# A change to a kernel

A Trainium2 kernel in raw Bass. Each change is traced through the code before it is run; then its result is given, and at the end why.

## The inputs

From the reference program:

~~~python
kernel_name = 'mk_conv_preact_d4_conv_nchw128_r2_f963cf'
~~~

The reference program's inputs, by name, type and shape:

~~~text
x: float32 [16, 64, 64, 64]
L0_conv_experts: float32 [4, 64, 64, 3, 3]
L0_conv_bias: float32 [4, 64]
L0_conv_w1: float32 [32, 64]
L0_conv_b1: float32 [32]
L0_conv_w2: float32 [4, 32]
L0_conv_b2: float32 [4]
L1_conv_w_d: float32 [64, 64, 9]
L1_conv_b_d: float32 [64]
L1_conv_w_u: float32 [64, 64, 9]
L1_conv_b_u: float32 [64]
L1_conv_w_r: float32 [64, 64, 9]
L1_conv_b_r: float32 [64]
L1_conv_w_l: float32 [64, 64, 9]
L1_conv_b_l: float32 [64]
L2_conv_qk_w: float32 [128, 64]
L2_conv_qk_b: float32 [128]
L2_conv_lepe_w: float32 [64, 1, 3, 3]
L2_conv_lepe_b: float32 [64]
L3_conv_w_d: float32 [64, 64, 9]
L3_conv_b_d: float32 [64]
L3_conv_w_u: float32 [64, 64, 9]
L3_conv_b_u: float32 [64]
L3_conv_w_r: float32 [64, 64, 9]
L3_conv_b_r: float32 [64]
L3_conv_w_l: float32 [64, 64, 9]
L3_conv_b_l: float32 [64]
~~~

## The kernel

This version passes the check below. Parts that the changes do not touch are left out, as marked.

~~~python
from contextlib import ExitStack
import concourse.bass as bass
from concourse import mybir
P = 128
B, C, H, W = 16, 64, 64, 64
HALF = 64
J = 32
GROUPS = 32
KTAPS = 9
NBLK = 5
NB = B // 2
PADJ = 2
STEPS = 63
# ... lines 14 to 19 left out
def semaphores(nc, ctx, tag):
    taken = []
    def sem(name):
        taken.append(nc.alloc_semaphore(name=f"{tag}_{name}"))
        return taken[-1]
    def clear():
        nc.clear_and_free_semaphores(taken)
# ... lines 27 to 172 stand in the diff
CH = 4
CB = J // CH
WP = W + 2
KE = 4
HID = 32
# ... lines 178 to 182 left out
class Chain:
    def __init__(self, eng, sem):
        self.eng, self.sem, self.count, self.offset = eng, sem, 0, 0
    def step(self, instruction):
        instruction.then_inc(self.sem, 1)
        self.count += 1
        self.eng.wait_ge(self.sem, self.offset + self.count)
    def carry(self, pause):
        self.eng.tensor_tensor(pause, pause, pause, ALU.mult).then_inc(self.sem, 1)
# ... lines 192 to 205 left out
def newton_rsqrt(eng, chain, out, guess, half_var, one_half, tmp, ready):
    for i in range(3):
# ... lines 208 to 210 left out
        if i < 2:
            chain.step(eng.tensor_tensor(guess, guess, tmp, ALU.mult))
    eng.tensor_tensor(out, guess, tmp, ALU.mult).then_inc(ready, 1)
def rsqrt_guess(nc, chain, guess, half, var):
    chain.step(nc.vector.tensor_scalar(half.bitcast(I32), var.bitcast(I32), 1, None, ALU.logical_shift_right))
    chain.step(nc.vector.tensor_scalar(var, var, 0.5, None, ALU.mult))
    return nc.vector.tensor_scalar(guess.bitcast(I32), half.bitcast(I32), -1.0, float(0x5f3759df), ALU.mult, ALU.add)
def dyn_conv(nc, ctx, S, x_in, x1_out, experts, bias_k, w1, b1, w2, b2, group_avg):
    def sb(name, shape, dt=F32):
# ... lines 220 to 226 stand in the diff
    w_mix = sb("w_mix", [P, 2 * 3, P])
    w_hi = sb("w_hi", [P, 2 * 3, P], F32R)
    w_lo = sb("w_lo", [P, 2 * 3, P], F32R)
    avg = sb("avg", [P, P])
    ones = sb("ones", [HID, P])
    w1s = sb("w1s", [P, HID])
    zeros = sb("zeros", [P, W])
# ... lines 234 to 246 left out
    conv = [ctx.enter_context(nc.psum_tensor(f"dc_conv{u}", [P, 512], F32)) for u in range(2)]
# ... lines 248 to 253 left out
    xn_ready, hi_ready, lo_ready = sem("xn_ready"), sem("hi_ready"), sem("lo_ready")
    conv_done, evac_done, w_ready = sem("conv_done"), sem("evac_done"), sem("w_ready")
    me_ready, group_done, var_ready = sem("me_ready"), sem("group_done"), sem("var_ready")
    rstd_ready, affine_ready, gmean_ready = sem("rstd_ready"), sem("affine_ready"), sem("gmean_ready")
    hid_done, h_ready, w2h_ready = sem("hid_done"), sem("h_ready"), sem("w2h_ready")
    logit_done, logit_ready, prob_ready = sem("logit_done"), sem("logit_ready"), sem("prob_ready")
    dve_step, pool_step = sem("dve_step"), sem("pool_step")
    RES, INP, BOTH = slice(0, 1), slice(1, 2), slice(0, 2)
    def chunk(t, q):
# ... lines 263 to 269 stand in the diff
        return INP if isinstance(n, int) and n == 0 else RES if isinstance(n, int) and n == B - 1 else BOTH
    def walk(eng, sample, chain=None, per_turn=0):
        sample(0, 0)
        sample(0, 1)
        with eng.Fori(0, TURNS) as t:
# ... lines 275 to 282 left out
    with nc.Block() as block:
        @block.sync
        def _(sp):
            def load(n, u):
                for half in range(2):
                    sp.dma_start(raw[u][half * HALF:(half + 1) * HALF, :, :],
                                 x_in[bass.ds(n, 1), :, :, half, :].rearrange("a c i w -> (a c) i w")
                                 ).then_inc(raw_in[u], 16)
            def store(n, u):
                sp.wait_ge(evac_done, n * CH + CH)
                sp.dma_start(x1_out[bass.ds(n, 1), :, :].rearrange("a p f -> (a p) f"),
                             raw[u][:, :, :].rearrange("p i w -> p (i w)")).then_inc(x1_stored, 16)
            for n in range(PER):
                load(n, n)
            with sp.Fori(0, B // PER - 1) as t:
                for u in range(PER):
                    n = t * PER + u
                    store(n, u)
                    sp.wait_ge(x1_stored, n * 16 + 16)
                    sp.wait_ge(s_done, n * 4 + 4)
                    load(n + PER, u)
            for n in range(B - PER, B):
                store(n, n % PER)
            sp.wait_ge(x1_stored, 16 * B)
        @block.gpsimd
        def _(pool):
            pool.dma_start(avg[:, :], group_avg).then_inc(consts_in, 16)
            for half in range(2):
                pool.dma_start(w1s[half * HALF:(half + 1) * HALF, :], w1).then_inc(consts_in, 16)
                pool.dma_start(bks[half * HALF:(half + 1) * HALF, :], bias_k).then_inc(consts_in, 16)
            pool.dma_start(b1s, b1.rearrange("(c a) -> c a", a=1)).then_inc(consts_in, 16)
            pool.dma_start(w2s, w2).then_inc(consts_in, 16)
            pool.dma_start(b2s, b2.rearrange("(a k) -> a k", a=1).to_broadcast([P, KE])).then_inc(consts_in, 16)
            chain = Chain(pool, pool_step)
            def rstd(r, parity, c):
                pool.wait_ge(var_ready, r + 1)
                newton_rsqrt(nc.gpsimd, chain, affine[parity][:, 0, c], guess[:, c], var[:, c], three_halves[:, c], sq_pool[:, c], rstd_ready)
# ... lines 320 to 326 stand in the diff
                low(n, 0)
                low(n, 1)
                rstd(n + 1, k % 2, cols(n))
                low(n, 2)
                low(n, 3)
            pool.wait_ge(set_up, 7)
            rstd(0, 1, INP)
            walk(pool, sample, chain, PER * NEWTON_STEPS)
            rstd(B + 1, 0, RES)
        @block.scalar
        def _(act):
            act.wait_ge(ex_zeroed, 1)
            for m, pi, po, kh in ((0, 0, 0, 1), (0, 0, 1, 0), (0, 1, 0, 2), (0, 1, 1, 1), (1, 0, 1, 2), (1, 1, 0, 0)):
                for k in range(KE):
                    act.dma_start(ex[pi * HALF:(pi + 1) * HALF, k, 3 * m:3 * m + 3, po * C:(po + 1) * C],
                                   experts[:, k, kh, :, :]).then_inc(ex_in, 16)
            def normalise(t, k, q):
                n, u, x = t * PER + k, q % 2, raw[k % PER]
                scale, shift = affine[(k + 1) % 2][:, 0, INP], affine[(k + 1) % 2][:, 1, INP]
                ev, od = slice(0, HALF), slice(HALF, P)
                act.wait_ge(affine_ready, n + 1)
                wait_from(act, lo_ready, n * CH + (q - 1))
# ... lines 349 to 360 stand in the diff
                nc.scalar.activation(h, hid_ps, ACT.Relu, bias=b1s, scale=0.5).then_inc(h_ready, 1)
            def exps(m):
                act.wait_ge(logit_ready, m + 1)
                nc.scalar.activation(prob, logit, ACT.Exp, accum_out=total).then_inc(prob_ready, 1)
            def to_slot(n, u, parity, round_):
                act.wait_ge(affine_ready, round_ + 1)
                for pw in range(2):
                    dst, src, scale, shift = slot_move(n, u, parity, 1, pw)
                    nc.scalar.activation(dst, src, ACT.Identity, bias=shift, scale=scale).then_inc(s_done, 1)
            def sample(t, k):
                n = t * PER + k
                first, last = isinstance(n, int) and n == 0, isinstance(n, int) and n == B - 1
# ... lines 373 to 390 left out
        def _(pe):
# ... lines 392 to 400 left out
            def products_high(n, q, m):
                g, u = n * CH + q, q % 2
                if m == 0:
                    pe.wait_ge(hi_ready, g + 1)
                    wait_from(pe, evac_done, g - 1)
                    if q == 0:
                        pe.wait_ge(w_ready, n + 1)
# ... lines 408 to 411 left out
            def products_low(n, q):
                g, u = n * CH + q, q % 2
                pe.wait_ge(lo_ready, g + 1)
# ... lines 415 to 418 left out
                mm.then_inc(conv_done, 1)
# ... lines 420 to 447 left out
        def _(dve):
# ... lines 449 to 458 left out
            def squares(c):
                chain.step(nc.vector.tensor_tensor(sq[:, c], mv[:, c, 0], mv[:, c, 0], ALU.mult))
                nc.vector.tensor_copy(me[:, c, 0], mv[:, c, 0])
                nc.vector.tensor_tensor(me[:, c, 1], sq[:, c], mv[:, c, 1], ALU.add).then_inc(me_ready, 1)
# ... lines 463 to 469 left out
            def group_affine(r, parity, c):
                dve.wait_ge(rstd_ready, r + 1)
                nc.vector.scalar_tensor_tensor(out=affine[parity][:, 1, c], in0=gs[:, c, 0], scalar=-1.0,
                                               in1=affine[parity][:, 0, c], op0=ALU.mult,
                                               op1=ALU.mult).then_inc(affine_ready, 1)
                dve.wait_ge(affine_ready, r + 1)
            def gate_mean(parity):
                nc.vector.tensor_scalar(gmean, mv[:, INP, 0], affine[parity][:, 0, INP], affine[parity][:, 1, INP],
                                        ALU.mult, ALU.add).then_inc(gmean_ready, 1)
            def to_slot(n, u, parity):
                for pw in range(2):
                    dst, src, scale, shift = slot_move(n, u, parity, 0, pw)
                    nc.vector.tensor_scalar(dst, src, scale, shift, ALU.mult, ALU.add).then_inc(s_done, 1)
            def gate_hidden(m):
                dve.wait_ge(h_ready, m + 1)
                nc.vector.tensor_scalar(w2h, w2s, h, None, ALU.mult).then_inc(w2h_ready, 1)
            def softmax_in(m):
# ... lines 487 to 489 left out
                nc.vector.tensor_scalar(logit, logit, top, None, ALU.subtract).then_inc(logit_ready, 1)
# ... lines 491 to 494 left out
            def mix(m, k):
                if k == 0:
                    added = nc.vector.tensor_scalar(w_mix[:, :, :], ex[:, 0, :, :], alpha[:, 0:1], None, ALU.mult)
                else:
                    chain.wait_for(marks["mix"])
                    added = nc.vector.scalar_tensor_tensor(out=w_mix[:, :, :], in0=ex[:, k, :, :], scalar=alpha[:, k:k + 1],
                                                           in1=w_mix[:, :, :], op0=ALU.mult, op1=ALU.add)
                marks["mix"] = chain.mark(added)
            def split_weights(m):
                wait_from(dve, conv_done, m * CH)
                chain.wait_for(marks["mix"])
                chain.step(nc.vector.tensor_copy(w_hi[:, :, :], w_mix[:, :, :]))
                nc.vector.tensor_tensor(w_lo[:, :, :], w_mix[:, :, :], w_hi[:, :, :].bitcast(F32),
                                        ALU.subtract).then_inc(w_ready, 1)
            def split_chunk(n, q):
# ... lines 510 to 516 stand in the diff
                nc.vector.scalar_tensor_tensor(out=x, in0=conv[q % 2][:, :], scalar=beff, in1=x,
                                               op0=ALU.add, op1=ALU.add).then_inc(evac_done, 1)
                dve.wait_ge(evac_done, g + 1)
                marks["result"] = chain.mark(nc.vector.bn_stats(bn[:, 0, q, :], x))
            def effective_bias():
                chain.step(nc.vector.tensor_tensor(bprod, bks, alpha, ALU.mult))
                chain.step(nc.vector.reduce_sum(beff, bprod, AX_X))
            def sample(t, k):
                n = t * PER + k
                first, last = isinstance(n, int) and n == 0, isinstance(n, int) and n == B - 1
# ... lines 527 to 599 left out
def attention(nc, ctx, S, x1, x2, x3, consts, cos_k, sin_k, cos_q, sin_q, wqk, bqk, lepe_w, lepe_b):
    def sb(name, shape, dt=F32):
        return ctx.enter_context(nc.sbuf_tensor(f"at_{name}", shape, dt))
    sem = semaphores(nc, ctx, "at")
# ... lines 604 to 676 left out
        return res[:, :, c * QR:(c + 1) * QR].rearrange("p c h -> p h c")
    def tap_views(t, c, out):
        kh, kw = t
        c0, c1 = (1 if kh == 0 else 0), (C - 1 if kh == 2 else C)
# ... lines 681 to 687 stand in the diff
    last = lambda m: isinstance(m, int) and m == B - 1
    with nc.Block() as block:
        @block.sync
        def _(sp):
            def load_x1(m):
                sp.dma_start(xr[:, :, :].rearrange("p i w -> p (i w)"),
                             x1[bass.ds(m * -1 + (B - 1), 1), :, :].rearrange("a p f -> (a p) f")).then_inc(x1_in, 16)
            def halves(ap, m):
                return [ap[bass.ds(m * -1 + (B - 1), 1)].rearrange("a c h w -> (a c) h w")[:, :, g * J:(g + 1) * J] for g in range(2)]
            def store_x2(m):
                sp.wait_ge(x2_ready, m + 1)
                for half in range(2):
                    sp.dma_start(x2[bass.ds(m * -1 + (B - 1), 1)].rearrange("a c (i q) w -> (a c) q i w", q=2)[:, half],
                                 xr[half * HALF:(half + 1) * HALF, :, :]).then_inc(x2_stored, 16)
            load_x1(0)
            store_x2(0)
            def sample(m):
                before, after = m * 32, m + 1
                if not isinstance(m, int):
                    m = sp.snap(m)
                    before, after = sp.snap(m * 32), sp.snap(m + 1)
                if not last(m):
                    sp.wait_ge(g_ready, after)
                sp.wait_ge(x2_stored, before + 32)
                if not last(m):
                    load_x1(m + 1)
                if not first(m):
                    for q in range(2):
                        sp.wait_ge(x3_stored[q], before)
                    sp.wait_ge(s_done, before)
                for g, src in enumerate(halves(x2, m)):
                    sp.dma_start(res[g * HALF:(g + 1) * HALF, :, :], src).then_inc(res_in, 16)
                if not last(m):
                    store_x2(m + 1)
                sp.wait_ge(out_added, m * 4 + 4)
                for g in range(2):
                    for q in range(2):
                        dst = x3[bass.ds(m * -1 + (B - 1), 1), q * HALF:(q + 1) * HALF, :].rearrange(
                            "a p (i w) -> (a p) i w", i=J)[:, :, g * J:(g + 1) * J]
                        src = res[g * HALF:(g + 1) * HALF, :, :].rearrange("p (i q) w -> p q i w", q=2)[:, q]
                        sp.dma_start(dst, src).then_inc(x3_stored[q], 16)
            walk(sp, sample)
            for q in range(2):
                sp.wait_ge(x3_stored[q], 32 * B)
        @block.gpsimd
        def _(pool):
# ... lines 734 to 740 left out
            for g in range(2):
                part = slice(g * HALF, (g + 1) * HALF)
                pool.dma_start(wq[part, part], wqk[:, 0:W]).then_inc(consts_in, 16)
                pool.dma_start(wk[part, part], wqk[:, W:2 * W]).then_inc(consts_in, 16)
                pool.dma_start(bq[part, :], bqk[0:W].rearrange("(c a) -> c a", a=1)).then_inc(consts_in, 16)
                pool.dma_start(lw[part, :], lepe_w).then_inc(consts_in, 16)
                pool.dma_start(lb[part, :], lepe_b.rearrange("(c a) -> c a", a=1)).then_inc(consts_in, 16)
            pool.dma_start(bk[:, :], bqk[W:2 * W].rearrange("(a k) -> a k", a=1).to_broadcast([P, W])).then_inc(consts_in, 16)
# ... lines 749 to 752 left out
            def to_result(m, c):
# ... lines 754 to 756 left out
                nc.gpsimd.tensor_tensor(res_rows(c), res_rows(c), lepe[c % 2], ALU.add).then_inc(out_added, 1)
# ... lines 758 to 794 left out
        def _(act):
# ... lines 796 to 845 left out
            def to_slot(m):
                act.wait_ge(affine_ready[RES], m + 1)
                for pw in range(2):
                    dst, src, scale, shift = slot_move(m, 1, pw)
# ... lines 850 to 882 left out
        def _(pe):
# ... lines 884 to 936 left out
            def turn_chunk(m, b):
# ... lines 938 to 941 left out
                for i in range(4):
                    row = b * 8 + i * 2
                    mm = nc.tensor.transpose(tk_ps[b % 2][:, i * P:(i + 1) * P], G[:, row:row + 2, :], ident)
                mm.then_inc(tr_done, 1)
            def k_chunk(m, b):
# ... lines 947 to 949 left out
                for i in range(4):
                    row = b * 8 + i * 2
# ... lines 952 to 1018 left out
        def _(dve):
# ... lines 1020 to 1024 left out
            def stats(kind):
# ... lines 1026 to 1031 left out
                nc.vector.tensor_tensor(me[:, c, 1], sq[:, c], mv[:, c, 1], ALU.add).then_inc(me_ready[kind], 1)
            def group_var(kind, r):
# ... lines 1034 to 1036 left out
                chain.step(nc.vector.tensor_tensor(sq[:, c], gs[:, c, 0], gs[:, c, 0], ALU.mult))
                chain.step(nc.vector.scalar_tensor_tensor(out=var[:, c], in0=gs[:, c, 1], scalar=GN_EPS, in1=sq[:, c],
                                                          op0=ALU.add, op1=ALU.subtract))
                rsqrt_guess(nc, chain, guess[:, c], sq[:, c], var[:, c]).then_inc(var_ready[kind], 1)
            def group_affine(kind, r):
                c = slice(kind, kind + 1)
                dve.wait_ge(rstd_ready[kind], r + 1)
                nc.vector.scalar_tensor_tensor(out=affine[:, 1, c], in0=gs[:, c, 0], scalar=-1.0,
                                               in1=affine[:, 0, c], op0=ALU.mult, op1=ALU.mult).then_inc(affine_ready[kind], 1)
# ... lines 1046 to 1052 stand in the diff
                    dve.wait_ge(x2_ready, m + 1)
                part_stats(INP, xr[:, q * 8:(q + 1) * 8, :].rearrange("p i w -> p (i w)"), q)
            def result_stats(m, q):
                if q == 0:
                    dve.wait_ge(out_added, m * 4 + 4)
                part_stats(RES, res[:, q * 16:(q + 1) * 16, :].rearrange("p i w -> p (i w)"), q)
            def to_slot(m):
                group_affine(RES, m)
                dve.wait_ge(affine_ready[RES], m + 1)
                for pw in range(2):
                    dst, src, scale, shift = slot_move(m, 0, pw)
                    nc.vector.tensor_scalar(dst, src, scale, shift, ALU.mult, ALU.add).then_inc(s_done, 8)
            def k_bias(m, b):
# ... lines 1066 to 1068 left out
                nc.vector.tensor_tensor(kt[b % 2][:, :, :], tk_ps[b % 2][:, :].rearrange("p (i j) -> p i j", i=8),
                                        bk[:, :].unsqueeze(1).to_broadcast([P, 8, W]), ALU.add).then_inc(kt_ready, 1)
            def k_elu(m, b):
# ... lines 1072 to 1074 left out
                nc.vector.scalar_tensor_tensor(out=k[:, :, :], in0=ke[b % 2][:, :, :], scalar=1.0, in1=k[:, :, :],
                                               op0=ALU.min, op1=ALU.add).then_inc(kk_ready, 1)
            def k_cos(m, b):
# ... lines 1078 to 1085 left out
                nc.vector.tensor_tensor(pairs(kcs[b % 2][:, :, 0, :]), pairs(k[:, :, :]), table(0, b), ALU.mult).then_inc(kc_ready, 1)
            def q_elu(m, c):
# ... lines 1088 to 1090 left out
                nc.vector.scalar_tensor_tensor(out=q[:, :, :], in0=q[:, :, :], scalar=1.0, in1=qr[c % 2][:, :, :],
                                               op0=ALU.min, op1=ALU.add).then_inc(qq_ready, 1)
# ... lines 1093 to 1098 left out
            def q_scale(m, c):
# ... lines 1100 to 1102 left out
                nc.vector.tensor_tensor(q[:, :, :], q[:, :, :], bank_rows(zb_ps), ALU.mult).then_inc(qz_ready, 1)
            def q_cos(m, c):
                g = m * 4 + c
                dve.wait_ge(qz_ready, g + 1)
                nc.vector.tensor_tensor(qr[c % 2][:, :, :], qe[c % 2][:, :, :], angle(0, c), ALU.mult).then_inc(qc_ready, 1)
            def tap(m, c, i):
# ... lines 1109 to 1115 left out
                done = nc.vector.scalar_tensor_tensor(out=out, in0=x, scalar=w, in1=out, op0=ALU.mult, op1=ALU.add)
                if i < len(DVE_TAPS) - 1:
                    marks["tap"] = chain.mark(done)
                else:
                    done.then_inc(taps_done, 1)
            def lepe_sum(m, c):
# ... lines 1122 to 1124 left out
                nc.vector.tensor_tensor(lepe[c % 2], lepe[c % 2], bank_rows(out_ps[c % 2]), ALU.add).then_inc(lepe_ready, 1)
            def weights(m):
                dve.wait_ge(rot_done, m + 1)
                chain.step(nc.vector.tensor_copy(ks, ks_ps))
                nc.vector.tensor_scalar(km[:, :], mask[:, 0:P:HD], ks, None, ALU.mult).then_inc(km_ready, 1)
                for i in range(2):
                    nc.vector.tensor_tensor(kvw[:, i, :].rearrange("p (g e) -> p g e", g=2),
                                            rot_ps[i].unsqueeze(1).to_broadcast([P, 2, W]),
                                            mask.rearrange("p (g e) -> p g e", g=2), ALU.mult).then_inc(kvw_ready, 1)
# ... lines 1134 to 1225 left out
            for i, t in enumerate(PE_TAPS):
                w = lw[:, 3 * t[0] + t[1]:3 * t[0] + t[1] + 1]
                nc.vector.tensor_scalar(diag[:, i, :], ident, w, None, ALU.mult).then_inc(set_up, 1)
# ... lines 1229 to 1240 left out
def attention_constants():
# ... lines 1242 to 1248 left out
    for d in range(W):
        for out in (d, d + HALF):
            even = d % 2 == 0
# ... lines 1252 to 1267 left out
BUFS = 4
def x3_loads(nc, x3, x3_buf, loaded):
    with nc.Block() as block:
        @block.sync
        def _(sp):
            for n in range(BUFS):
                sp.dma_start(x3_buf[n][:, :, :].rearrange("p i w -> p (i w)"), x3[n]).then_inc(loaded[n], 16)
def final_sum(nc, ctx, S, x3, out, x3_buf, loaded):
    out_buf = [ctx.enter_context(nc.sbuf_tensor(f"fs_out{u}", [P, J, W], F32)) for u in range(BUFS)]
    sem = semaphores(nc, ctx, "fs")
# ... lines 1278 to 1281 left out
    def walk(eng, sample):
        for u in range(BUFS):
            sample(u, 0, u)
        with eng.Fori(0, B // BUFS - 1) as t:
            for u in range(BUFS):
                sample(t * BUFS + (u + BUFS), t + 1, u)
    def part_sum(which, eng, n, u, half, parity):
        rows = slice(half * 16, half * 16 + 16)
# ... lines 1290 to 1296 stand in the diff
        def _(sp):
            with sp.Fori(0, B // BUFS - 1) as t:
                for u in range(BUFS):
                    n = t * BUFS + u
                    summed = sp.snap(n * COUNT + COUNT)
                    sp.wait_ge(added[0], summed)
                    sp.wait_ge(added[1], summed)
                    sp.dma_start(x3_buf[u][:, :, :].rearrange("p i w -> p (i w)"),
                                 x3[bass.ds(n + BUFS, 1)].rearrange("a p f -> (a p) f")).then_inc(loaded[u], 16)
        @block.scalar
        def _(act):
            with act.Fori(0, B // BUFS) as t:
                for u in range(BUFS):
                    n = t * BUFS + u
                    summed = act.snap(n * COUNT + COUNT)
                    act.wait_ge(added[0], summed)
                    act.wait_ge(added[1], summed)
                    for half in range(2):
                        act.dma_start(out[bass.ds(n, 1), :, half * J:(half + 1) * J, :].rearrange("a c h w -> (a c) (h w)"),
                                      out_buf[u][half * HALF:(half + 1) * HALF, :, :].rearrange("p h w -> p (h w)")
                                      ).then_inc(stored[u], 16)
            for u in range(BUFS):
                act.wait_ge(stored[u], 32 * (B // BUFS))
        @block.vector
        def _(dve):
            def sample(n, t, u):
                dve.wait_ge(loaded[u], t * 16 + 16)
                wait_from(dve, stored[u], t * 32)
                for half, parity in PARTS[0]:
                    part_sum(0, nc.vector, n, u, half, parity)
            walk(dve, sample)
        @block.gpsimd
        def _(pool):
            def sample(n, t, u):
                pool.wait_ge(loaded[u], t * 16 + 16)
                wait_from(pool, stored[u], t * 32)
                for half, parity in PARTS[1]:
                    part_sum(1, nc.gpsimd, n, u, half, parity)
            walk(pool, sample)
def build(nc, a, out):
    x1 = nc.dram_tensor("x1_scratch", [B, P, J * W], F32, kind="Internal").ap()
# ... lines 1338 to 1356 stand in the diff
                      a["L2_conv_qk_w"], a["L2_conv_qk_b"], a["L2_conv_lepe_w"], a["L2_conv_lepe_b"])
        x3_buf = [whole.enter_context(nc.sbuf_tensor(f"x3_buf{u}", [P, J, W], F32)) for u in range(BUFS)]
        loaded = [nc.alloc_semaphore(name=f"x3_loaded{u}") for u in range(BUFS)]
        x3_loads(nc, x3, x3_buf, loaded)
        scnn(3)
        with ExitStack() as ctx:
            final_sum(nc, ctx, S, x3, out, x3_buf, loaded)
# ... lines 1364 to 1370 left out
    for layer in (1, 3):
# ... lines 1372 to 1387 left out
~~~

## The check

Each version is built for the chip and then run in the instruction-level simulator with its race detector on. The run must end, and the outputs must be finite and agree with the reference within bounds. A version can fail by a data race, a semaphore race, a deadlock, NaN or inf, wrong values, a read of memory that it has not written, or a refusal by the build. The simulator fills memory that was never written with NaN and refuses most reads of bytes that still belong to an earlier tile.

## Change 1, to the kernel above

~~~diff
--- before.py
+++ after.py
@@ -27,146 +27,193 @@
         nc.all_engine_barrier()
     ctx.callback(clear)
     return sem
-def sweep_pair(nc, ctx, S, base, w_taps, biases, tag):
+BLOCKS = J + 1
+BLOCK = 2 * J * B
+def row_view(S, row, p):
+    return S[:, bass.ds(row, 1), :, p * NB:(p + 1) * NB].rearrange("p a j b -> p (a j) b")
+def column_view(S, w, p):
+    return S[:, 2:2 * BLOCKS, :, :].rearrange("p (a q) j b -> p a (q j) b", q=2)[:, :, bass.ds(w, 1), p * NB:(p + 1) * NB].rearrange(
+        "p a w b -> p a (w b)")
+def columns_of(S, n):
+    return S[:, 2:2 * BLOCKS, :, :].rearrange("p (a q) j b -> p a (q j) b", q=2)[:, :, :, bass.ds(n, 1)].rearrange("p a w b -> p a (w b)")
+class SweepWeights:
+    def __init__(self, nc, ctx, tag):
+        sb = lambda name, shape, dt=F32: ctx.enter_context(nc.sbuf_tensor(f"{tag}_{name}", shape, dt))
+        self.raw = sb("w_raw", [P, 4, NBLK * P])
+        self.bias = sb("bias", [P, 4])
+        self.neg_bias = sb("neg_bias", [P, 4])
+        sem = semaphores(nc, ctx, f"{tag}w")
+        self.zeroed = sem("zeroed")
+        self.loaded = [sem(f"loaded{k}") for k in range(4)]
+def load_sweep_weights(sp, weights, w_taps, biases):
+    for k in range(4):
+        blocks = weights.raw[:, k, :].rearrange("p (s o c) -> p s o c", s=NBLK, o=2)
+        for pi in range(2):
+            for po in range(2):
+                s0 = 1 if pi < po else 0
+                s1 = NBLK - 1 if pi > po else NBLK
+                t0 = 2 * s0 + pi - po
+                sp.dma_start(blocks[pi * HALF:(pi + 1) * HALF, s0:s1, po, :],
+                             w_taps[k][:, t0:t0 + 2 * (s1 - s0) - 1:2, :]).then_inc(weights.loaded[k], 16)
+        for half in range(2):
+            sp.dma_start(weights.bias[half * HALF:(half + 1) * HALF, k:k + 1],
+                         biases[k].rearrange("(c a) -> c a", a=1)).then_inc(weights.loaded[k], 16)
+LOADS = 6 * 16
+def sweeps(nc, ctx, S, weights, tag, fetch):
     def sb(name, shape, dt=F32):
         return ctx.enter_context(nc.sbuf_tensor(f"{tag}_{name}", shape, dt))
     sem = semaphores(nc, ctx, tag)
-    w_raw = sb("w_raw", [P, 2, NBLK * P])
-    w_hi = sb("w_hi", [P, 2, NBLK * P], F32R)
-    w_lo = sb("w_lo", [P, 2, NBLK * P], F32R)
-    bias = sb("bias", [P, 2])
-    neg_bias = sb("neg_bias", [P, 2])
+    w_raw, bias, neg_bias, loaded = weights.raw, weights.bias, weights.neg_bias, weights.loaded
+    w_hi = sb("w_hi", [P, 4, NBLK * P], F32R)
+    w_lo = sb("w_lo", [P, 4, NBLK * P], F32R)
     row_b = [sb(f"row_b{p}", [P, J, NB]) for p in range(2)]
     x_hi = [sb(f"x_hi{p}", [P, J + 2 * PADJ, NB], F32R) for p in range(2)]
     x_lo = [sb(f"x_lo{p}", [P, J + 2 * PADJ, NB], F32R) for p in range(2)]
     conv = [ctx.enter_context(nc.psum_tensor(f"{tag}_conv{p}", [P, 512], F32)) for p in range(2)]
-    w_zeroed = sem("w_zeroed")
-    w_loaded = sem("w_loaded")
-    b_loaded = sem("b_loaded")
     b_ready = sem("b_ready")
     w_hi_ready = sem("w_hi_ready")
-    w_ready = sem("w_ready")
+    w_ready, rest_ready = sem("w_ready"), sem("rest_ready")
     pads_ready = sem("pads_ready")
     row_b_ready = [sem(f"row_b_ready{p}") for p in range(2)]
     conv_done = [sem(f"conv_done{p}") for p in range(2)]
     new_ready = [sem(f"new_ready{p}") for p in range(2)]
     hi_ready = [sem(f"hi_ready{p}") for p in range(2)]
     lo_ready = [sem(f"lo_ready{p}") for p in range(2)]
-    def slots(p):
-        return slice(base + p * NB, base + (p + 1) * NB)
+    act_moved, dve_moved = sem("act_moved"), sem("dve_moved")
     def inner(tile):
         return tile[:, PADJ:PADJ + J, :]
-    def row_of(p, row):
-        return S[:, slots(p), row, :].rearrange("p b j -> p j b") if isinstance(row, int) else S[:, slots(p), row, :].rearrange("p b a j -> p (a j) b")
-    def sums(p):
-        return conv[p][:, 0:NB * J].rearrange("p (j b) -> p j b", b=NB)
-    def biased(p):
-        return row_b[p][:, :, :]
+    def line(k, at, p):
+        return row_view(S, at, p) if k < 2 else column_view(S, at, p)
+    def at_step(k, i):
+        return i + 1 if k % 2 == 0 else i * -1 + (STEPS - 1)
+    def done_before(k, i):
+        return i + k * STEPS
+    def turns_before(k, i):
+        return i + (k * STEPS + k // 2)
+    def quarter(hj, pw, ph):
+        src = S[pw * HALF:(pw + 1) * HALF, bass.ds(hj * 2 + ph, 1), :, :].rearrange("p a j b -> p (a j) b")
+        dst = S[ph * HALF:(ph + 1) * HALF, bass.ds(hj * 2 + 2, 2), :, :].rearrange("p q (j r) b -> p (q j) r b", r=2)[:, :, pw, :]
+        return dst, src
+    QUARTERS = [(0, 0), (1, 0), (0, 1), (1, 1)]
     with nc.Block() as block:
         @block.sync
         def _(sp):
-            sp.wait_ge(w_zeroed, 1)
-            for k in range(2):
-                blocks = w_raw[:, k, :].rearrange("p (s o c) -> p s o c", s=NBLK, o=2)
-                for pi in range(2):
-                    for po in range(2):
-                        s0 = 1 if pi < po else 0
-                        s1 = NBLK - 1 if pi > po else NBLK
-                        t0 = 2 * s0 + pi - po
-                        sp.dma_start(blocks[pi * HALF:(pi + 1) * HALF, s0:s1, po, :],
-                                     w_taps[k][:, t0:t0 + 2 * (s1 - s0) - 1:2, :]).then_inc(w_loaded, 16)
+            sp.wait_ge(weights.zeroed, 1)
+            fetch(sp)
+        @block.scalar
+        def _(act):
+            def biased_row(k, i, p):
+                act.wait_ge(hi_ready[p], turns_before(k, i) + 1)
+                nc.scalar.activation(row_b[p][:, :, :], line(k, at_step(k, i), p), ACT.Identity,
+                                     bias=bias[:, k:k + 1]).then_inc(row_b_ready[p], 1)
+            def move(hj, q):
+                nc.scalar.copy(*quarter(hj, *QUARTERS[q])).then_inc(act_moved, 1)
+            act.wait_ge(loaded[0], LOADS)
+            for p in range(2):
+                biased_row(0, 0, p)
+            for k in range(1, 4):
+                act.wait_ge(loaded[k], LOADS)
+                nc.scalar.copy(w_hi[:, k, :], w_raw[:, k, :]).then_inc(w_hi_ready, 1)
+            with act.Fori(0, STEPS - 1) as i:
+                for p in range(2):
+                    biased_row(0, act.snap(i + 1), p)
+            for p in range(2):
+                biased_row(1, 0, p)
+            def rows_and_moves(hj, odd, even, moved):
+                biased_row(1, odd, 0)
+                biased_row(1, odd, 1)
+                for p in range(2):
+                    act.wait_ge(new_ready[p], odd + STEPS)
+                wait_from(act, act_moved, moved)
+                move(hj, 0)
+                biased_row(1, even, 0)
+                move(hj, 1)
+                biased_row(1, even, 1)
+                move(hj, 2)
+                move(hj, 3)
+            rows_and_moves(J - 1, 1, 2, 0)
+            with act.Fori(0, J - 2) as t:
+                rows_and_moves(act.snap(t * -1 + (J - 2)), act.snap(t * 2 + 3), act.snap(t * 2 + 4), act.snap(t * 4 + 4))
+            for p in range(2):
+                act.wait_ge(new_ready[p], 2 * STEPS)
+            act.wait_ge(act_moved, 4 * (J - 1))
+            move(0, 0)
+            move(0, 1)
+            for k in range(2, 4):
+                with act.Fori(0, STEPS) as i:
+                    for p in range(2):
+                        biased_row(k, act.snap(i), p)
         @block.gpsimd
         def _(pool):
-            for k in range(2):
-                for half in range(2):
-                    pool.dma_start(bias[half * HALF:(half + 1) * HALF, k:k + 1],
-                                   biases[k].rearrange("(c a) -> c a", a=1)).then_inc(b_loaded, 16)
-        @block.scalar
-        def _(act):
-            act.wait_ge(b_loaded, 64)
-            for k in range(2):
-                with act.Fori(0, STEPS) as i:
-                    row = act.snap(i + 1 if k == 0 else i * -1 + (STEPS - 1))
-                    step = act.snap(i + (k * STEPS + 1))
-                    for p in range(2):
-                        act.wait_ge(hi_ready[p], step)
-                        nc.scalar.activation(biased(p), row_of(p, bass.ds(row, 1)),
-                                             ACT.Identity, bias=bias[:, k:k + 1]).then_inc(row_b_ready[p], 1)
+            for k in range(1, 4):
+                pool.wait_ge(w_hi_ready, k)
+                nc.gpsimd.tensor_tensor(w_lo[:, k, :], w_raw[:, k, :], w_hi[:, k, :].bitcast(F32), ALU.subtract).then_inc(rest_ready, 1)
         @block.vector
         def _(dve):
-            nc.vector.memset(w_raw[:, :, :], 0.0).then_inc(w_zeroed, 1)
+            def split(p, row, turns):
+                nc.vector.tensor_scalar(inner(x_hi[p]), row, 1.0, None, ALU.mult).then_inc(hi_ready[p], 1)
+                dve.wait_ge(hi_ready[p], turns)
+                nc.vector.tensor_tensor(inner(x_lo[p]), row, inner(x_hi[p]).bitcast(F32), ALU.subtract).then_inc(lo_ready[p], 1)
+            def step(k, i, p):
+                done = done_before(k, i)
+                row = line(k, at_step(k, i), p)
+                dve.wait_ge(row_b_ready[p], done + 1)
+                dve.wait_ge(conv_done[p], done + 1)
+                nc.vector.scalar_tensor_tensor(
+                    out=row, in0=conv[p][:, 0:NB * J].rearrange("p (j b) -> p j b", b=NB),
+                    scalar=neg_bias[:, k:k + 1], in1=row_b[p][:, :, :],
+                    op0=ALU.max, op1=ALU.add).then_inc(new_ready[p], 1)
+                dve.wait_ge(new_ready[p], done + 1)
+                split(p, row, turns_before(k, i) + 2)
+            nc.vector.memset(w_raw[:, :, :], 0.0).then_inc(weights.zeroed, 1)
             for p in range(2):
                 nc.vector.memset(x_hi[p][:, :, :].bitcast(F32), 0.0).then_inc(pads_ready, 1)
                 nc.vector.memset(x_lo[p][:, :, :].bitcast(F32), 0.0).then_inc(pads_ready, 1)
-            dve.wait_ge(b_loaded, 64)
-            nc.vector.tensor_scalar_mul(neg_bias[:, :], bias[:, :], -1.0).then_inc(b_ready, 1)
             dve.wait_ge(pads_ready, 4)
             for p in range(2):
-                nc.vector.tensor_copy(inner(x_hi[p]), row_of(p, 0)).then_inc(hi_ready[p], 1)
-                dve.wait_ge(hi_ready[p], 1)
-                nc.vector.tensor_tensor(inner(x_lo[p]), row_of(p, 0), inner(x_hi[p]).bitcast(F32), ALU.subtract).then_inc(lo_ready[p], 1)
-            dve.wait_ge(w_loaded, 8 * 16)
-            nc.vector.tensor_copy(w_hi[:, :, :], w_raw[:, :, :]).then_inc(w_hi_ready, 1)
-            dve.wait_ge(w_hi_ready, 1)
-            nc.vector.tensor_tensor(w_lo[:, :, :], w_raw[:, :, :], w_hi[:, :, :].bitcast(F32),
-                                    ALU.subtract).then_inc(w_ready, 1)
+                split(p, line(0, 0, p), 1)
+            dve.wait_ge(loaded[0], LOADS)
+            nc.vector.tensor_copy(w_hi[:, 0, :], w_raw[:, 0, :]).then_inc(b_ready, 1)
             dve.wait_ge(b_ready, 1)
-            for k in range(2):
+            nc.vector.tensor_tensor(w_lo[:, 0, :], w_raw[:, 0, :], w_hi[:, 0, :].bitcast(F32), ALU.subtract).then_inc(w_ready, 1)
+            for k in range(1, 4):
+                dve.wait_ge(loaded[k], LOADS)
+            nc.vector.tensor_scalar_mul(neg_bias[:, :], bias[:, :], -1.0).then_inc(b_ready, 1)
+            dve.wait_ge(b_ready, 2)
+            for k in range(4):
+                if k == 2:
+                    dve.wait_ge(act_moved, 4 * (J - 1))
+                    for q in range(2, 4):
+                        nc.vector.tensor_copy(*quarter(0, *QUARTERS[q])).then_inc(dve_moved, 1)
+                    dve.wait_ge(act_moved, 4 * (J - 1) + 2)
+                    dve.wait_ge(dve_moved, 2)
+                    for p in range(2):
+                        dve.wait_ge(conv_done[p], 2 * STEPS)
+                        split(p, line(2, 0, p), 2 * STEPS + 2)
                 with dve.Fori(0, STEPS) as i:
-                    row = dve.snap(i + 1 if k == 0 else i * -1 + (STEPS - 1))
-                    step = dve.snap(i + (k * STEPS + 1))
                     for p in range(2):
-                        new = row_of(p, bass.ds(row, 1))
-                        dve.wait_ge(row_b_ready[p], step)
-                        dve.wait_ge(conv_done[p], step)
-                        nc.vector.scalar_tensor_tensor(
-                            out=new, in0=sums(p), scalar=neg_bias[:, k:k + 1], in1=biased(p),
-                            op0=ALU.max, op1=ALU.add).then_inc(new_ready[p], 1)
-                        dve.wait_ge(new_ready[p], step)
-                        nc.vector.tensor_scalar(inner(x_hi[p]), new, 1.0, None, ALU.mult).then_inc(hi_ready[p], 1)
-                        dve.wait_ge(hi_ready[p], step + 1)
-                        nc.vector.tensor_tensor(inner(x_lo[p]), new, inner(x_hi[p]).bitcast(F32), ALU.subtract).then_inc(lo_ready[p], 1)
+                        step(k, dve.snap(i), p)
         @block.tensor
         def _(pe):
-            pe.wait_ge(w_ready, 1)
-            for k in range(2):
+            for k in range(4):
+                if k == 0:
+                    pe.wait_ge(w_ready, 1)
+                else:
+                    pe.wait_ge(rest_ready, k)
                 with pe.Fori(0, STEPS) as i:
-                    step = pe.snap(i + (k * STEPS + 1))
+                    turns = pe.snap(turns_before(k, i) + 1)
                     for p in range(2):
                         out = conv[p][:, 0:NB * J]
-                        pe.wait_ge(hi_ready[p], step)
+                        pe.wait_ge(hi_ready[p], turns)
                         for s in range(NBLK):
                             for n, w in enumerate((w_hi, w_lo)):
                                 nc.tensor.matmul(out, w[:, k, s * P:(s + 1) * P], x_hi[p][:, s:s + J, :],
                                                  start=(s == 0 and n == 0), stop=False)
-                        pe.wait_ge(lo_ready[p], step)
+                        pe.wait_ge(lo_ready[p], turns)
                         for s in range(NBLK):
                             mm = nc.tensor.matmul(out, w_hi[:, k, s * P:(s + 1) * P], x_lo[p][:, s:s + J, :],
                                                   start=False, stop=(s == NBLK - 1))
                         mm.then_inc(conv_done[p], 1)
-def relayout(nc, ctx, S, tag):
-    MOVES = [[(0, 0, 0, J), (1, 0, 0, J), (0, 1, 0, J // 2)], [(0, 1, J // 2, J), (1, 1, 0, J)]]
-    sem = semaphores(nc, ctx, tag)
-    moved = [sem(f"moved_{e}") for e in ("dve", "act")]
-    def quarter(b, pw, ph, h0, h1):
-        src = S[pw * HALF:(pw + 1) * HALF, bass.ds(b + 1, 1), :, :].rearrange("p a (h q) w -> p (a q) h w", q=2)[:, ph, h0:h1]
-        dst = S[ph * HALF:(ph + 1) * HALF, bass.ds(b, 1), :, :].rearrange("p a (w q) h -> p (a q) h w", q=2)[:, pw, h0:h1]
-        return dst, src
-    with nc.Block() as block:
-        @block.vector
-        def _(dve):
-            with dve.Fori(0, B) as b:
-                for move in MOVES[0]:
-                    nc.vector.tensor_copy(*quarter(b, *move)).then_inc(moved[0], 1)
-                for m, moves in zip(moved, MOVES):
-                    dve.wait_ge(m, b * len(moves) + len(moves))
-        @block.scalar
-        def _(act):
-            with act.Fori(0, B) as b:
-                for move in MOVES[1]:
-                    nc.scalar.copy(*quarter(b, *move)).then_inc(moved[1], 1)
-                for m, moves in zip(moved, MOVES):
-                    act.wait_ge(m, b * len(moves) + len(moves))
 def wait_from(eng, sem, value):
     if not isinstance(value, int) or value > 0:
         eng.wait_ge(sem, value)
@@ -220,7 +267,7 @@
         return ctx.enter_context(nc.sbuf_tensor(f"dc_{name}", shape, dt))
     sem = semaphores(nc, ctx, "dc")
     raw = [sb(f"raw{u}", [P, J, W]) for u in range(PER)]
-    xn = S[:, 0, :, :].rearrange("p a b -> p (a b)").rearrange("p (u m i w) -> p u m i w", u=2, m=2, i=CB)
+    xn = [S[:, 2 * J:2 * BLOCKS, :, :].rearrange("p q j b -> p (q j b)").rearrange("p (m i w) -> p m i w", m=2, i=CB), sb("xn1", [P, 2, CB, W])[:, :, :, :]]
     xz_hi = [sb(f"xz_hi{u}", [P, 2, CB, WP], F32R) for u in range(2)]
     xz_lo = [sb(f"xz_lo{u}", [P, 2, CB, WP], F32R) for u in range(2)]
     ex = sb("ex", [P, KE, 2 * 3, P])
@@ -263,7 +310,7 @@
         return t[:, q * CB:(q + 1) * CB, :].rearrange("p i w -> p (i w)")
     def slot_move(n, u, parity, ph, pw):
         part = slice(ph * HALF, (ph + 1) * HALF)
-        dst = S[pw * HALF:(pw + 1) * HALF, bass.ds(n + 1, 1), :, :].rearrange("p a (h q) w -> p (a q) h w", q=2)[:, ph]
+        dst = S[pw * HALF:(pw + 1) * HALF, ph:2 * J:2, :, bass.ds(n, 1)].rearrange("p h w a -> p h (w a)")
         src = raw[u][part, :, :].rearrange("p i (w q) -> p q i w", q=2)[:, pw]
         return dst, src, affine[parity][part, 0, RES], affine[parity][part, 1, RES]
     def cols(n):
@@ -320,7 +367,7 @@
             def low(n, q):
                 u = q % 2
                 pool.wait_ge(hi_ready, n * CH + (q + 1))
-                nc.gpsimd.tensor_tensor(xz_lo[u][:, :, :, 1:W + 1], xn[:, u, :, :, :],
+                nc.gpsimd.tensor_tensor(xz_lo[u][:, :, :, 1:W + 1], xn[u],
                                         xz_hi[u][:, :, :, 1:W + 1].bitcast(F32), ALU.subtract).then_inc(lo_ready, 1)
             def sample(t, k):
                 n = t * PER + k
@@ -349,12 +396,12 @@
                 parts = [(slice(0, P), 0, 0, q * CB, CB), (ev, 1, 0, q * CB + 1, CB), (od, 1, 0, q * CB - 1, CB)]
                 if q == 0:
                     parts[2] = (od, 1, 1, 0, CB - 1)
-                    nc.scalar.activation(xn[od, u, 1, 0, :], zeros[od, :], ACT.Identity).then_inc(xn_ready, 1)
+                    nc.scalar.activation(xn[u][od, 1, 0, :], zeros[od, :], ACT.Identity).then_inc(xn_ready, 1)
                 if q == CH - 1:
                     parts[1] = (ev, 1, 0, q * CB + 1, CB - 1)
-                    nc.scalar.activation(xn[ev, u, 1, CB - 1, :], zeros[ev, :], ACT.Identity).then_inc(xn_ready, 1)
+                    nc.scalar.activation(xn[u][ev, 1, CB - 1, :], zeros[ev, :], ACT.Identity).then_inc(xn_ready, 1)
                 for part, m, to, at, rows in parts:
-                    nc.scalar.activation(xn[part, u, m, to:to + rows, :], x[part, at:at + rows, :], ACT.Identity,
+                    nc.scalar.activation(xn[u][part, m, to:to + rows, :], x[part, at:at + rows, :], ACT.Identity,
                                          bias=shift[part, :], scale=scale[part, :]).then_inc(xn_ready, 1)
             def hidden(m):
                 act.wait_ge(hid_done, m + 1)
@@ -510,7 +557,7 @@
                 g, u = n * CH + q, q % 2
                 dve.wait_ge(xn_ready, n * NORM_OPS[-1] + NORM_OPS[q])
                 wait_from(dve, conv_done, g - 1)
-                nc.vector.tensor_copy(xz_hi[u][:, :, :, 1:W + 1], xn[:, u, :, :, :]).then_inc(hi_ready, 1)
+                nc.vector.tensor_copy(xz_hi[u][:, :, :, 1:W + 1], xn[u]).then_inc(hi_ready, 1)
             def residual(g, u_raw, q):
                 dve.wait_ge(conv_done, g + 1)
                 x = chunk(raw[u_raw], q)
@@ -681,7 +728,7 @@
         return out[:, :, c0:c1], T[:, kw + c * QR:kw + (c + 1) * QR, c0 + kh - 1:c1 + kh - 1]
     def slot_move(m, g, pw):
         part = slice(g * HALF, (g + 1) * HALF)
-        dst = S[pw * HALF:(pw + 1) * HALF, bass.ds(m * -1 + B, 1), :, g * 16:(g + 1) * 16].rearrange("p a h w -> p (a h) w")
+        dst = S[pw * HALF:(pw + 1) * HALF, 0:2 * J, g * 16:(g + 1) * 16, bass.ds(m * -1 + (B - 1), 1)].rearrange("p h w a -> p h (w a)")
         src = res[part, :, :].rearrange("p c (w q) -> p q c w", q=2)[:, pw]
         return dst, src, affine[part, 0, RES:RES + 1], affine[part, 1, RES:RES + 1]
     first = lambda m: isinstance(m, int) and m == 0
@@ -1046,7 +1093,7 @@
             def add_x1(m):
                 dve.wait_ge(x1_in, m * 16 + 16)
                 nc.vector.tensor_tensor(xr[:, :, :], xr[:, :, :],
-                                        S[:, bass.ds(m * -1 + (B - 1), 1), :, :].rearrange("p a w i -> p i (a w)"),
+                                        columns_of(S, m * -1 + (B - 1)),
                                         ALU.add).then_inc(x2_ready, 1)
             def input_stats(m, q):
                 if q == 0:
@@ -1290,7 +1337,7 @@
         src, dst = slice(parity * HALF, (parity + 1) * HALF), slice(half * HALF, (half + 1) * HALF)
         eng.tensor_tensor(out_buf[u][dst, :, :].rearrange("p (i q) w -> p q i w", q=2)[:, parity],
                           x3_buf[u][src, rows, :],
-                          S[src, bass.ds(n, 1), :, rows].rearrange("p a w i -> p i (a w)"),
+                          columns_of(S, n)[src, rows, :],
                           ALU.add).then_inc(added[which], COUNT // len(PARTS[which]))
     with nc.Block() as block:
         @block.sync
@@ -1338,19 +1385,17 @@
     x2 = nc.dram_tensor("x2_scratch", [B, C, H, W], F32, kind="Internal").ap()
     x3 = nc.dram_tensor("x3_scratch", [B, P, J * W], F32, kind="Internal").ap()
     with ExitStack() as whole:
-        S = whole.enter_context(nc.sbuf_tensor("S", [P, B + 1, H, J], F32))
-        def scnn(layer):
-            for first, second, base in (("d", "u", 1), ("r", "l", 0)):
-                with ExitStack() as ctx:
-                    names = [f"L{layer}_conv_{{}}_{k}" for k in (first, second)]
-                    sweep_pair(nc, ctx, S, base, [a[n.format("w")] for n in names], [a[n.format("b")] for n in names],
-                               f"L{layer}{first}{second}")
-                if base:
-                    with ExitStack() as ctx:
-                        relayout(nc, ctx, S, f"L{layer}re")
+        S = whole.enter_context(nc.sbuf_tensor("S", [P, 2 * BLOCKS, J, B], F32))
         with ExitStack() as ctx:
             dyn_conv(nc, ctx, S, a["x"], x1, a["L0_conv_experts"], a["L0_conv_bias"], a["L0_conv_w1"], a["L0_conv_b1"],
                      a["L0_conv_w2"], a["L0_conv_b2"], a["group_avg"])
+        def fetch(layer, weights):
+            names = [f"L{layer}_conv_{{}}_{k}" for k in "durl"]
+            return lambda sp: load_sweep_weights(sp, weights, [a[n.format("w")] for n in names], [a[n.format("b")] for n in names])
+        def scnn(layer):
+            with ExitStack() as ctx:
+                weights = SweepWeights(nc, ctx, f"L{layer}")
+                sweeps(nc, ctx, S, weights, f"L{layer}", fetch(layer, weights))
         scnn(1)
         with ExitStack() as ctx:
             attention(nc, ctx, S, x1, x2, x3, a["matrices"], a["cos_k"], a["sin_k"], a["cos_q"], a["sin_q"],
~~~

### Trace

1. The hunks, in order.
   - Sweeps: `sweep_pair` and `relayout` become `SweepWeights`, `load_sweep_weights` and `sweeps`. These run four sweeps in one block with moves inside, `w_raw/w_hi/w_lo` [P,4,640], and semaphores `zeroed`, `loaded[k]`, `rest_ready`, `act_moved`, `dve_moved`.
   - dyn_conv: `xn` becomes a list (S rows 64-65, and a new `xn1`). `slot_move` writes `S[..., ph:2*J:2, :, n]`. The users of `xn` change spelling.
   - attention: `slot_move` and `add_x1` use the new layout.
   - final_sum: reads `columns_of(S, n)`.
   - build: S becomes [P, 66, 32, 16], with one `scnn` context per layer.

2. Space. S was 17*64*32*4 = 139264 bytes and is now 66*32*16*4 = 135168. In dyn_conv CB = 8, so `xn1` is 2*8*64*4 = 4096 bytes, and the sum is exactly 139264 as before. `scnn(3)` also has `x3_buf` live: 135168 + 32768 + weights 3*10240 + biases 32 + `row_b` 2048 + `x_hi` 2304 + `x_lo` 2304 = 205344. The Trainium skill gives about 208 KiB usable (212992), so the printed buffers fit with about 7.5 KiB spare.

3. Does dyn_conv's scratch collide with its output? `S[:, 2*J:2*BLOCKS]` is rows 64-65, 2*32*16 = 1024 elements, which equals m*i*w = 2*8*64. `slot_move` writes rows ph, ph+2, ..., at most 63. Disjoint. Raw partitions are (row parity, c), so row 2i+ph, column 2j+pw lands at `S[(pw,c), 2i+ph, j, n]`. Vector takes ph 0 and Scalar ph 1: different rows. Over 16 samples every byte of rows 0-63 is written before `scnn(1)` reads row 0.

4. Weight loading. Each k has 4 tap DMAs and 2 bias DMAs, so 96 = `LOADS`. Each `loaded[k]` is awaited only at its full count, which is what the Trainium skill requires when DMAs share a semaphore. The memset increments `zeroed` before `fetch`. For k = 0, Vector makes hi, waits `b_ready` 1, makes lo, and signals `w_ready`. For k = 1..3, Scalar copies hi after `loaded[k]`, Pool waits `w_hi_ready` k and writes lo, and PE waits `rest_ready` k. Pool operands are all SBUF. `neg_bias` follows all four loads, and `b_ready` 2 is awaited. Since lo subtracts the stored hi, the pair is consistent. Closed.

5. Counts on `hi_ready[p]`. The initial split gives 1. `step(0,0)` expects 0+2 = 2, and `step(0,62)` gives 64. `step(1,0)` expects 63+2 = 65, and the last one 127. The extra split at k = 2 expects 2*63+2 = 128. `step(2,0)` expects 126+1+2 = 129, with 191 at the end. `step(3,0)` expects 189+1+2 = 192, ending at 254. PE waits for 1, 64, 128 and 191 at the first turn of each sweep: all match. `conv_done` and `row_b_ready` advance once per step, and `done_before` + 1 gives 1, 64, 127, 190. The split at count 127 is never consumed by PE. Before `x_hi` is rewritten, Vector waits `conv_done` 126 and `dve_moved` 2, which later instructions on its own queue raise.

6. Are the biased rows all produced? k = 0: the call with 0, then i+1 for 0..61, giving 1..62. k = 1: 0, then (1,2), then t = 0..29 giving (3,4)..(61,62). k = 2, 3: 0..62. Each rewrites `row_b[p]` only after `hi_ready` of the preceding step, which Vector raises after awaiting `new_ready`, so the old `row_b` has been read. That holds.

7. Moves: `quarter(hj)` reads rows 2hj and 2hj+1 and writes rows 2hj+2 and 2hj+3. Is a source overwritten early, or read before it is final?
   - First: hj = 31 reads 62, 63 and writes 64, 65. `new_ready` >= 1+63 = 64 means `step(1,0)` has written row 62; row 63 was final.
   - t = 0: hj = 30, odd 3; `new_ready` >= 66 means row 60 is done, and `act_moved` >= 4 means hj = 31 has read 62, 63 before they are overwritten. Vector's low split of row 62 precedes `step(1,2)`, with PE's `lo_ready` wait between.
   - Middle: hj = 15 has t = 15, odd 33, `new_ready` 96, so step 32 wrote row 30 = 2*15; moved = 64 = 16*4.
   - Last in loop: t = 29, hj = 1, odd 61, `new_ready` 124, so row 2 is done; moved = 120.
   
   Meanwhile the even biased row reads 2hj-2 and Vector writes 2hj-1 and 2hj-2, below the moved rows.

8. The last block is split. Scalar waits `new_ready` 126 and `act_moved` 124 (31*4), then writes rows 2, 3 of partitions 0-63. Vector waits 124 and writes rows 2, 3 of partitions 64-127 from row 1. Destinations are disjoint. Vector then waits `act_moved` 126 and `dve_moved` 2 before splitting column 0. Scalar's `biased_row(2,0)` waits `hi_ready` 128, so it sees Vector's moves too. Does the 124 wait close a cycle? Scalar's step 62 row needs `hi_ready` 126, raised by `step(1,61)` as 63+61+2 = 126, before Vector reaches that wait. No cycle.

9. Move addressing. The destination merges q (stride 512) and j (count 16, stride 32): 16*32 = 512, so the merge is exact. Source jj lands at column 2jj+pw, as `column_view` expects with `(q j)` = 64 columns. Both pw and both ph cover every byte of rows 2-65, so neither stale `xn` nor unwritten memory is read. Column sweeps use 32 x 8 tiles.

10. Attention no longer has a slot shift. `add_x1(m)` reads batch 15-m in rows 2-65; `slot_move` writes batch 15-m in rows 0-63. Could the write precede the read? `to_slot` waits for `affine_ready[RES]` of m, raised from statistics of `out_added` for m. That result starts from `res` loaded after `x2_stored`, which follows `x2_ready` of that `add_x1`. `add_x1(m+1)` reads batch 14-m, different bytes in every row. Columns g*16..g*16+15 separate the two writing engines. Sizes 64 x 16 match `src`.

11. final_sum: `columns_of` gives [P,32,64] in (row parity, c), row, column order, the same view as before; the slice [64,16,64] matches `x3_buf`. Merging a trailing size-one dynamic axis into `(w a)` is a build detail the printed lines do not settle, but it names no extra element. Steps such as 1024 elements are within the 16-bit field.

12. Weighing: no count, address or legality fault was found. The riskiest new access is the in-sweep move that writes rows still recently read. It is closed by `wait_from(act, act_moved, moved)` with `act.wait_ge(new_ready[p], odd + STEPS)`. The forecast is a pass, the residue being builder handling of the new views and Scalar's rounding into F32R.

Verdict before the run: it passes the check (chance of passing: 83 in 100).

### Result

The version passed the check. It also gave the right result on a Trainium2 chip.

## Why change 1 passed

A near version failed with a data race:

~~~text
RaceCondition: Single-core race (core 0)
WRITE(S) without proper synchronization with prior op READ(S) which is Activation instruction #450, but this WRITE is only synchronized with Activation instructions through #449.
Prior Instruction I-3121 : ACT TensorCopy out=[dt.float32@S_set:R[Activation_tmp_3134][[33792, 64], [32, 32], [1, 16]]] in=[dt.float32@S_set:R[Activation_tmp_3128][[33792, 64], [1, 512]]]  update:S[L1_act_moved]++1
Current Instruction I-3063 : ACT TensorCopy out=[dt.float32@S_set:R[Activation_tmp_3082][[33792, 64], [32, 32], [1, 16]]] in=[dt.float32@S_set:R[Activation_tmp_3074][[33792, 64], [1, 512]]]  update:S[L1_act_moved]++1
~~~

From that version to this one:

~~~diff
--- before.py
+++ after.py
@@ -120,11 +120,10 @@
             for p in range(2):
                 biased_row(1, 0, p)
-            with act.Fori(0, J - 1) as t:
-                hj = act.snap(t * -1 + (J - 1))
-                odd, even = act.snap(t * 2 + 1), act.snap(t * 2 + 2)
+            def rows_and_moves(hj, odd, even, moved):
                 biased_row(1, odd, 0)
                 biased_row(1, odd, 1)
                 for p in range(2):
                     act.wait_ge(new_ready[p], odd + STEPS)
+                wait_from(act, act_moved, moved)
                 move(hj, 0)
                 biased_row(1, even, 0)
@@ -133,6 +132,10 @@
                 move(hj, 2)
                 move(hj, 3)
+            rows_and_moves(J - 1, 1, 2, 0)
+            with act.Fori(0, J - 2) as t:
+                rows_and_moves(act.snap(t * -1 + (J - 2)), act.snap(t * 2 + 3), act.snap(t * 2 + 4), act.snap(t * 4 + 4))
             for p in range(2):
                 act.wait_ge(new_ready[p], 2 * STEPS)
+            act.wait_ge(act_moved, 4 * (J - 1))
             move(0, 0)
             move(0, 1)
@@ -180,4 +183,5 @@
             for k in range(4):
                 if k == 2:
+                    dve.wait_ge(act_moved, 4 * (J - 1))
                     for q in range(2, 4):
                         nc.vector.tensor_copy(*quarter(0, *QUARTERS[q])).then_inc(dve_moved, 1)
~~~

The place most easily broken is the two-row shift inside sweep 1. `quarter(hj, ...)` writes rows 2hj+2 and 2hj+3, which the preceding round of moves read as its sources. `wait_from(act, act_moved, moved)` covers this: at hj = 30 the value is 4, so all four hj = 31 moves have completed. At hj = 1 it is 120, and `4 * (J - 1)` = 124 guards the last block on both Scalar and Vector.

The near version lacked these waits. Its message names two Activation TensorCopy instructions that both update `L1_act_moved`: a write of S after an unordered read of S. Without the wait, `new_ready >= odd + STEPS`, like the `hi_ready` waits just before it, shows no more than the preceding `biased_row(1, even, 1)` consumed. The next Scalar instruction is `move(hj, 2)`. That fits "through #449" against #450. The likely pair is therefore move 2 of one turn (reading partitions 0-63 of row 2hj+1) and move 0 of the next (writing partitions 0-63 of that row).

The rule comes from the message: issue order on Scalar is not accepted as order for these two instructions; a semaphore wait that covers the earlier instruction, or an explicit drain, is needed. The PSUM page calls Scalar's queue strict FIFO, yet the checker still demands the wait. The near version on a chip: not run.

The trace in hindsight. The forecast was right. Step 7 decided it, by pairing `act_moved >= 4`, 64 and 120 with the earlier reads; step 8 did the same for 124.

Step 5 is false in "which later instructions on its own queue raise": the two `tensor_copy` calls that increment `dve_moved` are issued before `dve.wait_ge(dve_moved, 2)`. Raised later, they would hang Vector.

The other counts recompute correctly, among them 205344 bytes and the `hi_ready` values 127, 128, 129, 192 and 254. Step 10 rests partly on left-out attention lines. The result settles step 11's view-merging doubt and step 12's on rounding into F32R.

To carry over. When a loop shifts data in place so that one turn's destination is the preceding turn's source, check that a semaphore wait that covers those earlier reads (or, where the same engine writes, an explicit drain) comes before the write, even on one engine, and again where the final turn is split over two engines.
